# A change to a kernel

A Trainium2 kernel in raw Bass. Each change is traced through the code before it is run; then its result is given, and at the end why.

## The inputs

From the reference program:

~~~python
kernel_name = 'mk_gnn_preln_d2_gnn_r8_5acd78'
~~~

The reference program's inputs, by name, type and shape:

~~~text
x: float32 [12500, 64]
src: int32 [212500]
dst: int32 [212500]
edge_attr_16: float32 [212500, 16]
edge_type_8: int32 [212500]
L0_gnn_edge_matrix: float32 [8, 4096]
L0_gnn_w_ih: float32 [192, 64]
L0_gnn_w_hh: float32 [192, 64]
L0_gnn_b_ih: float32 [192]
L0_gnn_b_hh: float32 [192]
L1_gnn_W_att1: float32 [144, 144]
L1_gnn_b_att1: float32 [144]
L1_gnn_W_att2: float32 [1, 144]
L1_gnn_b_att2: float32 [1]
L1_gnn_W_lin: float32 [64, 64]
L1_gnn_b_lin: float32 [64]
L1_gnn_W_ih: float32 [192, 64]
L1_gnn_b_ih: float32 [192]
L1_gnn_W_hh: float32 [192, 64]
L1_gnn_b_hh: float32 [192]
~~~

## The kernel

This version passes the check below. Parts that the changes do not touch are left out, as marked.

~~~python
import concourse.bass as bass
from concourse import mybir
from contextlib import ExitStack
P = 128
N_NODES = 12500
N_EDGES = 212500
HID = 64
ATTR = 16
TYPES = 8
GATES = 3 * HID
H1 = 2 * HID + ATTR
BANK = 512
N_WIN = -(-N_NODES // P)
NW = 4 * -(-N_WIN // 4)
# ... lines 15 to 18 left out
TILES = SLOTS // P
# ... lines 20 to 23 left out
NS = 4
BODY = GV * NS
VISITS = BODY * -(-(-(-N_EDGES // P) + N_WIN - 1) // BODY)
LOOPS = VISITS // BODY
CS = 6
# ... lines 29 to 37 left out
REC0 = 2
# ... lines 39 to 43 left out
PARTS = 3
PW = PARTS * H1 // 2
# ... lines 46 to 48 left out
BIAS = BIAS0 + HID + GATES + HID
# ... lines 50 to 53 left out
EPS = 1.0e-5
# ... lines 55 to 60 left out
STREAMS = 4
HALVES = 2
R_STEP = HALVES * 4 + 1
STREAM_TILES = TILES // (STREAMS * HALVES)
RANK_LOOPS = STREAM_TILES // NS
G_LOOPS = NW // 4
G_PAIRS = 10
PAIR_LOOPS = NW // 2 // G_PAIRS
H_SLOTS = 5
# ... lines 70 to 75 stand in the diff
        self.eng, self.sem = eng, sem
        self.base = self.k = self.i = self.per = 0
    def body(self, i, per):
        if not self.per:
            self.base += self.k
        self.i, self.per, self.k = i, per, 0
    def end_body(self):
        assert self.k == self.per, (self.k, self.per)
        self.k = 0
    def end_loop(self, n):
        self.base += n * self.per
        self.i = self.per = self.k = 0
# ... lines 88 to 93 left out
    def link(self, ins):
        self.need(self.do(ins))
def first(i):
    return isinstance(i, int) and i == 0
def build(nc, x, src, dst, attr, etype, edge_matrix, w_ih0, w_hh0, b_ih0, b_hh0,
          w_att1, b_att1, w_att2, b_att2, w_lin, b_lin, w_ih1, b_ih1, w_hh1, b_hh1, out):
    f32, i32, bf16, u16 = mybir.dt.float32, mybir.dt.int32, mybir.dt.bfloat16, mybir.dt.uint16
    ALU = mybir.AluOpType
    ACT = mybir.ActivationFunctionType
    AX = mybir.AxisListType
    ENG = mybir.EngineType
    ds = bass.ds
# ... lines 106 to 108 left out
    def sem(name):
        return ctx.enter_context(nc.semaphore(name))
# ... lines 111 to 121 left out
    with ctx:
# ... lines 123 to 126 left out
        p_d = dram("src_part", [P, NW * PW])
        xs_d = dram("x_kept", [P, NW * HID])
        h_d = dram("h_kept", [P, NW * HID])
        h0T_d = dram("h0_turned", [HID, NW * P])
        hT_d = dram("h_turned", [HID, NW * P])
# ... lines 132 to 134 left out
        xs = wide[:, 0:NW * HID].rearrange("p (w k) -> p w k", k=HID)
# ... lines 136 to 147 left out
        RING = 8700
        ring = sb("ring", [P, RING])
        ident = sb("ident", [P, P])
        iota = sb("iota", [P, P])
        ones = sb("ones", [P, P])
# ... lines 153 to 155 left out
        small = sb("small", [P, 512])
        zeros = sb("zeros", [P, 3 * ATTR])
        AT = sb("AT", [P, TYPES * HID])
        wst0 = sb("wst0", [P, HID + GATES])
# ... lines 160 to 162 left out
        wab = sb("wab", [P, 2 * H1])
# ... lines 164 to 172 left out
        eps_t = sb("eps_t", [P, 1])
# ... lines 174 to 186 left out
        seed = sb("seed", [P, HALVES * STREAMS, P])
        dbc = sb("dbc", [P, P])
        unsorted = sb("unsorted", [1, 1], i32)
        before = sb("before", [P, 1], i32)
        out_of_order = sb("out_of_order", [P, 1])
        at = [0]
        def part(t, n, limit):
            at[0] += n
            assert at[0] <= limit, at[0]
            return t[:, at[0] - n:at[0]]
# ... lines 197 to 208 left out
        src_T = scan
        swin_T = part(big, COLS // 2, NW * H1).bitcast(bf16)
        q_tab = big.rearrange("p (w j) -> p w j", j=H1)
# ... lines 212 to 233 left out
        h0m = ring[:, 6780:6780 + H_SLOTS * 2 * P].rearrange("p (s u n) -> p s u n", s=H_SLOTS, u=2)
        at[0] = 0
# ... lines 236 to 244 left out
        place_T = ring[:, 5100:5100 + TILES]
        at[0] = 0
# ... lines 247 to 254 left out
        at[0] = 0
# ... lines 256 to 262 left out
        C_mp = part(ring, CS * GV * PARTS // 2, RING).bitcast(bf16).rearrange("p (s u k) -> p s u k", s=CS, u=GV)
        C_raw, C_s, C_r, C_tm, C_pen, C_mo, C_mr, C_df, C_cr, C_mg, C_z, C_d, C_p = (marks(CS) for _ in range(13))
        C_zero, C_step = part(ring, GV, RING), part(ring, GV, RING)
        C_mn = part(ring, 1 + CS * GV, RING)
        at[0] = 0
        C_V = groups(h[:, :, :].rearrange("p w k -> p (w k)"), CS, ROW, NW * HID)
# ... lines 269 to 279 stand in the diff
        G_t = pairs(2 * HID)
        G_n, G_u, G_v, G_d, G_e = (pairs(HID) for _ in range(5))
        G_c = pairs(2 * HID)
        hm = big[:, 0:NW * P].rearrange("p (w n) -> p w n", n=P)
        has = part(ring, NW, RING)
# ... lines 285 to 287 left out
        bank = [banks[:, j * BANK:(j + 1) * BANK] for j in range(8)]
# ... lines 289 to 291 left out
        def by_window(j):
            return banks[:, j * BANK:(j + 2) * BANK].rearrange("p (u n) -> p u n", u=2)
        def two(b, k):
            return b[:, 0:2 * k].rearrange("p (u k) -> p u k", u=2)
        block = ctx.enter_context(nc.Block())
        own = {e: sem(f"{e}_step") for e in ("dve", "pool")}
        turns = {e: sem(f"{e}_turns") for e in ("dve", "pool", "pe", "act")}
        w_split, w_out, w_back, at_sub = sem("w_split"), sem("w_out"), sem("w_back"), sem("at_sub")
        r_T, r_c = sem("r_T"), sem("r_c")
        a_idx, s_is, s_kl, s_seed = sem("a_idx"), sem("s_is"), sem("s_kl"), sem("s_seed")
# ... lines 302 to 308 stand in the diff
        s_flagp, s_flag = sem("s_flagp"), sem("s_flag")
        d_step, d_attr, d_ready, d_sc, d_free, d_sent, d_back, d_ids = (
            sem(f"d_{k}") for k in ("step", "attr", "ready", "sc", "free", "sent", "back", "ids"))
        t_st, t_keep, a_g = sems("t_st", 2), sems("t_keep", 2), sems("a_g", NS)
# ... lines 313 to 323 stand in the diff
        b_pad, b_padout, b_sent = sem("b_pad"), sem("b_padout"), sem("b_sent")
        c_add, c_mn, c_N, c_kl, c_S, c_St, c_STc, c_pre, c_sp, c_pt, c_pc, c_MKt, c_df, c_cr, c_mg, c_d, c_p, c_W, c_ag, c_acc = (
            sem(f"c_{k}") for k in ("add", "mn", "N", "kl", "S", "St", "STc", "pre", "sp", "pt", "pc", "MKt", "df", "cr", "mg", "d", "p", "W", "ag", "acc"))
        c_raw, c_s, c_mm = sem("c_raw"), sem("c_s"), sem("c_mm")
# ... lines 328 to 335 stand in the diff
        N_CINIT = 8
        X_LOADS = [16, 32] + [0] * (CS - 2)
        H0_LOADS = [X_LOADS[j] + (16 * (NW // 2 // H_SLOTS) if j < H_SLOTS else 0) for j in range(CS)]
        C_LOADS = [H0_LOADS[j] + 16 * GV * C_LOOPS for j in range(CS)]
        def turn(eng, name):
            eng.sem_inc(turns[name], 1)
# ... lines 342 to 381 left out
        def run_ticks(eng, tick, depth, ch=None, per=0, ns=NS, loops=LOOPS):
            def body(i, slots, alive):
                for s in slots:
                    tick(i, s, {k: ((s - k) % ns, i if s >= k else i - 1) for k in range(depth) if alive(s, k)})
            def straight(i, slots, alive):
                body(i, slots, alive)
                if ch:
                    ch.base, ch.k = ch.base + ch.k, 0
            straight(0, range(ns), lambda s, k: s >= k)
            straight(1, range(ns), lambda s, k: True)
            if ch:
                ch.base -= 2 * per
            with eng.Fori(2, loops) as i:
                if ch:
                    ch.body(i, per)
                body(i, range(ns), lambda s, k: True)
                if ch:
                    ch.end_body()
            if ch:
                ch.end_loop(loops)
            straight(loops, range(depth - 1), lambda s, k: s < k)
        def written_out(tick, depth, n):
            for k in range(n + depth - 1):
                tick(k, {d: k - d for d in range(depth) if 0 <= k - d < n})
        def loop(eng, n, body, start=0):
            if start == 0:
                body(0)
                start = 1
            with eng.Fori(start, n) as i:
                body(i)
        def after(eng, s, t, j, back=0, slots=NS, incs=1):
# ... lines 413 to 415 left out
        def after_c(eng, s, t, j, back=0, incs=1):
            after(eng, s, t, j, back, CS, incs)
        def after_g(eng, s, t, j, back=0, incs=1):
            after(eng, s, t, j, back, G_PAIRS, incs)
        def after2(eng, s, t, j, back=0, incs=1):
            after(eng, s, t, j, back, 2, incs)
        @block.sync
        def _(sp):
# ... lines 424 to 476 left out
            def load_blocks(i):
                for j in range(2):
                    if not first(i):
                        sp.wait_ge(at_T, i * 2 * PARTS)
                    sp.dma_start(A_at[:, j, :].rearrange("p (t k) -> p t k", k=ATTR),
                                 at_src[ds(i * 2 + j, 1)].rearrange("a p t k -> (a p) t k")).then_inc(at_in[j], 16)
# ... lines 483 to 511 stand in the diff
                for s in range(NS):
                    r = regs(ENG.SP, wfirst, i * NS + s, TILES - GV, 1)
                    if not first(i):
                        sp.wait_ge(b_sc[s], 16 * GV * i)
                    sp.dma_start(B_at[:, s, :, :], attrT_t[ds(r[0], GV), :, :].rearrange("t k p -> k t p")).then_inc(b_in[s], 16)
            for k in range(EARLY):
                loop(sp, 4 * (k + 1), load_attrT, 4 * k)
# ... lines 519 to 525 stand in the diff
            sp.wait_ge(b_sent, 1)
            sp.wait_ge(b_padout, 32)
            sp.dma_start(wide[:, NW * HID:N_WIN * PW], p_d[:, NW * HID:N_WIN * PW]).then_inc(p_back, 16)
            sp.wait_ge(s_vtab, 2)
            def load_rows(i):
                for s in range(CS):
                    r = regs(ENG.SP, wtile, i * C_BODY + s * GV, TILES - 1)
                    after_c(sp, c_W, s, i, CS)
                    for u in range(GV):
                        sp.dma_start(C_V[:, s, u, :], tile_of(rows_t, r[u])).then_inc(c_in[s], 16)
            loop(sp, C_LOOPS, load_rows)
            n_w = 2 * G_PAIRS
            def back(c):
                sp.dma_start(hm[0:HID, c * n_w:(c + 1) * n_w, :].rearrange("p w n -> p (w n)"), hT_d[:, c * n_w * P:(c + 1) * n_w * P]).then_inc(c_in[c], 16)
                sp.dma_start(wide[:, c * n_w * HID:(c + 1) * n_w * HID], xs_d[:, c * n_w * HID:(c + 1) * n_w * HID]).then_inc(c_in[c], 16)
            def h_back(c):
                sp.dma_start(h[:, c * n_w:(c + 1) * n_w, :].rearrange("p w k -> p (w k)"), h_d[:, c * n_w * HID:(c + 1) * n_w * HID]).then_inc(c_in[c], 16)
# ... lines 543 to 548 left out
            for c in range(2, PAIR_LOOPS):
                back(c)
# ... lines 551 to 557 stand in the diff
            sp.wait_ge(s_final, 16 * (PAIR_LOOPS + 1))
        @block.gpsimd
        def _(pool):
# ... lines 561 to 563 left out
            g.memset(ones[:, :], 1.0).then_inc(s_const, 1)
            ch.link(g.memset(ident[:, :], 0.0))
            g.memset(eps_t[:, :], EPS).then_inc(s_const, 1)
# ... lines 567 to 599 left out
            def gather(i):
                for b in range(KEPT // GV):
# ... lines 602 to 607 left out
                    turn(pool, "pool")
                    for u in range(GV):
                        g.indirect_dma_start(
# ... lines 611 to 623 stand in the diff
                    after(pool, b_row, s, i, incs=2)
                    after(pool, b_pos, s, i, incs=2)
                    turn(pool, "pool")
# ... lines 627 to 692 left out
        def _(act):
# ... lines 694 to 703 left out
            for j, (_, n, _, outs) in enumerate(turned):
                for (lo, hi), to in outs:
                    a.copy(to, bank[j // 4][lo:hi, (j % 4) * P:(j % 4) * P + n]).then_inc(s_wcopied, 1)
# ... lines 707 to 713 stand in the diff
                for m in range(0, BLOCKS, 4):
                    c = min(4, BLOCKS - m)
                    last = a.copy(to[:, m:m + c, :], four(bank[4 + m // 4], P)[:, 0:c])
                last.then_inc(r_c, 1)
            std(1, slice(0, FIRST_W))
# ... lines 719 to 742 left out
            def pick(i, k=None):
                for s in range(NS):
# ... lines 745 to 749 left out
                    if k is not None and s < PARTS:
                        for j in range(2):
                            act.wait_ge(at_T, k * 2 * PARTS + 2 * s + j + 1)
                            if not first(k):
                                act.wait_ge(at_st[j * PARTS + s], 16 * k)
                            a.copy(A_atT[:, j, s, :], bank[6 + j][:, 0:P]).then_inc(at_cp, 1)
                        c = [n for n, pair in enumerate(PAIRS) if pair[0] == s]
                        for j in range(2):
                            act.wait_ge(at_cp, k * 2 * PARTS + 2 * s + j + 1)
                            act.dma_start(at_dst[ds(k * 2 + j, 1), :, c[0]:c[-1] + 1, :].rearrange("b q c p -> (b q) c p"),
                                          A_atT[:, j, s, :].unsqueeze(1).to_broadcast([P, len(c), P])).then_inc(at_st[j * PARTS + s], 16)
            pick(0)
            pick(1, 0)
# ... lines 763 to 801 stand in the diff
                    after(act, b_DT, s, i)
                    after(act, b_hr, s, i, NS)
                    a.copy(B_DT[:, s, :, :], four(bank_b[s % 2], P)).then_inc(b_DTc, 1)
# ... lines 805 to 815 left out
            def tick(i, s, stages):
# ... lines 817 to 835 left out
                if 0 in stages:
                    after_c(act, c_St, s, i)
                    after_c(act, c_mm, s, i, CS)
                    a.activation(C_STb[:, s, :, :], four(bank_b[0], P), ACT.Identity, bias=ones[:, 0:1], scale=-1.0).then_inc(c_STc, 1)
                if 2 in stages:
# ... lines 841 to 843 left out
                    a.copy(C_PT[0:PARTS * GV, t % 2, :], bank_b[1][0:PARTS * GV, 0:P]).then_inc(c_pc, 1)
            run_ticks(act, tick, 5, None, 0, CS, C_LOOPS)
# ... lines 846 to 862 stand in the diff
            mm = nc.tensor.matmul
            tr = nc.tensor.transpose
            pe.wait_ge(s_const, N_CONST)
            pe.wait_ge(s_w, 16 * N_WDMA)
            for j, (t, n, end, _) in enumerate(turned):
                tr(bank[j // 4][0:end, (j % 4) * P:(j % 4) * P + n], t, ident[0:n, 0:n]).then_inc(s_wT, 1)
            pe.wait_ge(s_wcopied, WCOPIES)
            mm(bank[5][:, 0:GATES], raw_lin, whh1T[:, :], start=True, stop=True).then_inc(s_fold, 1)
            pe.wait_ge(s_h, 1)
# ... lines 872 to 969 left out
            def rest(i, s):
# ... lines 971 to 1002 left out
            with pe.Fori(COUNT_LOOPS, COUNT_LOOPS + RANK_LOOPS) as i:
                sums0(i, True, True)
            with pe.Fori(COUNT_LOOPS + RANK_LOOPS, TILE_LOOPS) as i:
                sums0(i, True)
            with pe.Fori(TILE_LOOPS, LOOPS) as i:
# ... lines 1008 to 1053 stand in the diff
                    after(pe, b_D, s, i)
                    after(pe, b_DTc, s, i, 2)
                    for u in range(GV):
                        last = tr(bank_b[s % 2][:, u * P:(u + 1) * P], B_D[:, s, u, :], ident_b[:, :])
# ... lines 1058 to 1130 left out
            run_ticks(pe, tick, 6, None, 0, CS, C_LOOPS)
            pe.wait_ge(n_ones, 1)
            def update1(k, stages):
# ... lines 1134 to 1156 stand in the diff
            v = nc.vector
            ch = Chain(dve, own["dve"])
# ... lines 1159 to 1161 left out
            v.memset(xs[:, N_WIN - 1:NW, :], 0.0).then_inc(s_padded, 1)
            v.memset(before[:, :], 0).then_inc(s_padded, 1)
            v.memset(raw_lin, 0.0).then_inc(s_padded, 1)
            v.memset(wab[HID:P, :], 0.0).then_inc(s_padded, 1)
            v.memset(AT[HID:P, :], 0.0).then_inc(s_padded, 1)
            v.memset(t_hT[HID:P, :, :, :], 0.0).then_inc(s_padded, 1)
            v.memset(wst0[0:HID, 0:HID], 0.0).then_inc(s_padded, 1)
            v.memset(wst0[HID:P, GATES:BIAS0], 0.0).then_inc(s_padded, 1)
# ... lines 1170 to 1192 stand in the diff
            dve.wait_ge(c_in[1], X_LOADS[1])
            normalise(2, slice(FIRST_W, NW))
            def count(c, ids, out, w):
                c.link(v.tensor_scalar(out, ids, iota[:, ds(w, 1)], None, ALU.is_equal, ALU.add, accum_out=cnt[:, ds(w, 1)]))
# ... lines 1197 to 1221 left out
            total = brow[:, 0:BIAS]
# ... lines 1223 to 1449 left out
            def candidate(j, t, gates, sT, sV):
                after_g(dve, sT, t, j)
                ch.link(v.scalar_tensor_tensor(G_u[:, t % 2, :, :], G_t[:, t % 2, :, 0:HID], 1.0, gates[:, :, GATES:4 * HID], ALU.add, ALU.mult))
                v.scalar_tensor_tensor(G_v[:, t % 2, :, :], G_u[:, t % 2, :, :], 0.5, gates[:, :, 0:HID], ALU.mult, ALU.add).then_inc(sV, 1)
            def mix(j, t, hid, sN):
                after_g(dve, sN, t, j)
# ... lines 1456 to 1494 stand in the diff
                for s in range(NS):
                    r = regs(ENG.DVE, wtile, i * BODY + s * GV, TILES - 1)
                    kl = kl_all[:, ds(i * BODY + s * GV, GV)]
                    after(dve, b_DT, s, i, NS)
                    v.tensor_tensor(B_D[:, s, :, :], iota_b[:, :].unsqueeze(1).to_broadcast([P, GV, P]),
# ... lines 1500 to 1505 left out
                    ch.link(v.scalar_tensor_tensor(B_sh[:, s, :], B_rec[:, s, :, 1], -BIG, B_in[:, s, :], ALU.add, ALU.mult))
                    if not first(i):
                        dve.wait_ge(b_sc[s], 16 * GV * i)
                    v.tensor_copy(B_row[:, s, :, ROW_SRC], B_rec[:, s, :, 0]).then_inc(b_pos, 1)
                    v.tensor_scalar(B_pos[:, s, :], B_sh[:, s, :], BIG, None, ALU.add).then_inc(b_pos, 1)
# ... lines 1511 to 1517 stand in the diff
            visit_table(1)
            v.memset(acc[:, :, :], 0.0).then_inc(c_init, 1)
            v.memset(sel, 0.0).then_inc(c_init, 1)
            dve.wait_ge(c_init, 2)
            v.tensor_copy(sel[0:PARTS * GV, :].rearrange("p (u n) -> p u n", u=GV),
                          sel_a[:, :].unsqueeze(2).to_broadcast([PARTS * GV, GV, P])).then_inc(c_init, 1)
            v.memset(C_PT, 0.0).then_inc(c_init, 1)
            v.memset(wbase_all[:, 0:1], -float(P)).then_inc(c_init, 1)
# ... lines 1526 to 1599 left out
            ch.link(v.tensor_scalar(tmp_w, has, -1.0, 1.0, ALU.mult, ALU.add))
            ch.link(v.tensor_tensor(tmp_w, tmp_w, acc[:, :, HID], ALU.add))
            ch.link(v.memset(G_c[:, :, :, 0:HID], 0.0))
            v.reciprocal(rden, tmp_w).then_inc(n_ones, 1)
            dve.wait_ge(n_ones, 1)
# ... lines 1605 to 1624 stand in the diff
        'L1_gnn_W_lin', 'L1_gnn_b_lin', 'L1_gnn_W_ih', 'L1_gnn_b_ih', 'L1_gnn_W_hh', 'L1_gnn_b_hh']
_OUTS = [((12500, 64), 'float32')]
# ... lines 1627 to 1643 left out
~~~

## The check

Each version is built for the chip and then run in the instruction-level simulator with its race detector on. The run must end, and the outputs must be finite and agree with the reference within bounds. A version can fail by a data race, a semaphore race, a deadlock, NaN or inf, wrong values, a read of memory that it has not written, or a refusal by the build. The simulator fills memory that was never written with NaN and refuses most reads of bytes that still belong to an earlier tile.

## Change 1, to the kernel above

~~~diff
--- before.py
+++ after.py
@@ -70,6 +70,13 @@
 FIRST_W = 20
 T_PAIRS = NW // 2
 AT_SQRT, AT_FLAG, AT_COUNTS, AT_SORT, AT_TURN, AT_BOUND = 7, 13, 16, 19, (22, 24), (27, 30, 32)
+G_GROUP = 5
+N_GROUPS = NW // 2 // G_GROUP
+G_NORM = (G_GROUP + 1, G_GROUP + 2, G_GROUP + 3, G_GROUP + 4)
+G_LAG = 2 * G_GROUP + 1
+G_SLOTS = NW // 2 + G_LAG + 2
+G_STORE = G_LAG + 5
+RSQRT_BITS = 0x5f3759df
 ROWS_A = 16 * ((P - 1) // 16)
 class Chain:
     def __init__(self, eng, sem):
@@ -269,11 +276,11 @@
         spare = acc_flat
         at[0] = 0
         recs1 = part(spare, TILES * 2, NW * HID).rearrange("p (t k) -> p t k", k=2)
-        P_in = part(spare, 4 * HID, NW * HID).rearrange("p (s u k) -> p s u k", s=2, u=2)
-        P_hT = part(spare, 4 * P, NW * HID).rearrange("p (s u k) -> p s u k", s=2, u=2)
-        at[0] = 0
-        P_out = part(ring, 4 * PW, RING).bitcast(bf16).rearrange("p (s u a k) -> p s u a k", s=2, u=2, a=PARTS)
-        P_rest = part(ring, 4 * H1, RING).rearrange("p (s u k) -> p s u k", s=2, u=2)
+        P_hT = [t.rearrange("p (u k) -> p u k", u=2) for t in (AT[:, 0:2 * P], AT[:, 2 * P:4 * P])]
+        P_out = seed[:, :, :].rearrange("p j n -> p (j n)")[:, 0:4 * PW].bitcast(bf16).rearrange("p (s u a k) -> p s u a k", s=2, u=2, a=PARTS)
+        P_raw = ring[:, 2304:2304 + 4 * H1].rearrange("p (s u k) -> p s u k", s=2, u=2)
+        P_rest = ring[:, 8190:8190 + 2 * H1].rearrange("p (u k) -> p u k", u=2)
+        G_sq = ring[:, 3072:3072 + 4 * G_GROUP * HID].rearrange("p (b w k) -> p b w k", b=2, k=HID)
         at[0] = 0
         def pairs(n):
             return part(ring, 4 * n, RING).rearrange("p (s u n) -> p s u n", s=2, u=2)
@@ -302,7 +309,7 @@
         r_H, r_mm, r_pos = sem("r_H"), sem("r_mm"), sem("r_pos")
         s_const, s_padded, s_ids, s_w, s_attr = (sem(f"s_{k}") for k in ("const", "padded", "ids", "w", "attr"))
         s_wT, s_wcopied = sem("s_wT"), sem("s_wcopied")
-        s_var, s_std, s_h = sem("s_var"), sem("s_std"), sem("s_h")
+        s_var, s_std, s_h, s_sq = sem("s_var"), sem("s_std"), sem("s_h"), sem("s_sq")
         s_kA = sem("s_kA")
         s_iotav = sem("s_iotav")
         s_cnt, s_tot, s_cc, s_vsums, s_vcols, s_vtab = (sem(f"s_{k}") for k in ("cnt", "tot", "cc", "vsums", "vcols", "vtab"))
@@ -313,11 +320,11 @@
         b_in, b_sc, c_in = sems("b_in", NS), sems("b_sc", NS), sems("c_in", CS)
         at_in, at_st = sems("at_in", 2), sems("at_st", 2 * PARTS)
         at_T, at_cp, s_constb = sem("at_T"), sem("at_cp"), sem("s_constb")
-        p_h, p_ones, p_T, p_Tc, p_mm, p_q, p_p, p_back = (sem(f"p_{k}") for k in ("h", "ones", "T", "Tc", "mm", "q", "p", "back"))
+        p_ones, p_raw, p_T, p_Tc, p_mm, p_q, p_p, p_back = (sem(f"p_{k}") for k in ("ones", "raw", "T", "Tc", "mm", "q", "p", "back"))
         p_st = sems("p_st", 2)
         t_T, t_Tc, t_mm, t_cp = (sem(f"t_{k}") for k in ("T", "Tc", "mm", "cp"))
         s_bd, s_bp = sem("s_bd"), sem("s_bp")
-        n_in, s_fold = sem("g1_in"), sem("s_fold")
+        n_in, s_fold, s_dev = sem("g1_in"), sem("s_fold"), sem("s_dev")
         a_D, a_mm = sem("a_D"), sem("a_mm")
         a_acc, a_zero, a_done = sem("a_acc"), sem("a_zero"), sem("a_done")
         b_D, b_pos, b_DT, b_DTc, b_hr, b_row = (sem(f"b_{k}") for k in ("D", "pos", "DT", "DTc", "hr", "row"))
@@ -328,8 +335,7 @@
         kept = sem("kept")
         c_init, c_new, c_pen = sem("c_init"), sem("c_new"), sem("c_pen")
         g_T, g_Tc, g_mm, g_t, g_v, g_n, g_x = (sem(f"g0_{k}") for k in ("T", "Tc", "mm", "t", "v", "n", "x"))
-        n_c, n_T, n_Tc, n_mm, n_t, n_v, n_n, n_x = (
-            sem(f"g1_{k}") for k in ("c", "T", "Tc", "mm", "t", "v", "n", "x"))
+        n_c = sem("g1_c")
         n_ones, s_final = sem("n_ones"), sem("s_final")
         N_CONST = 8
         N_CONSTB = 11
@@ -483,29 +489,32 @@
             loop(sp, AT_LOOPS, load_blocks)
             for b in range(2):
                 sp.wait_ge(t_keep[b], 32 * (T_PAIRS // 2))
-            def load_h0T(i):
-                for t in range(G_PAIRS):
-                    if not (first(i) and t < H_SLOTS):
-                        sp.wait_ge(g_mm, i * G_PAIRS + t - H_SLOTS + 1)
-                    sp.dma_start(h0m[0:HID, t % H_SLOTS, :, :].rearrange("p u n -> p (u n)"),
-                                 h0T_d[:, ds((i * G_PAIRS + t) * 2 * P, 2 * P)]).then_inc(c_in[t % H_SLOTS], 16)
-            loop(sp, PAIR_LOOPS, load_h0T)
-            def store_p(i):
-                for s in range(2):
-                    after2(sp, p_p, s, i)
-                    sp.dma_start(p_d[:, ds((i * 2 + s) * 2 * PW, 2 * PW)],
-                                 P_out[:, s, :, :, :].rearrange("p u a k -> p (u a k)").bitcast(f32)).then_inc(p_st[s], 16)
-                    sp.dma_start(hT_d[:, ds((i * 2 + s) * 2 * P, 2 * P)],
-                                 P_hT[0:HID, s, :, :].rearrange("p u k -> p (u k)")).then_inc(p_st[s], 16)
-            sp.wait_ge(g_x, 2 * G_LOOPS)
+            for k in range(NW // 2 + G_STORE):
+                if k < NW // 2:
+                    if k >= H_SLOTS:
+                        sp.wait_ge(g_mm, k - H_SLOTS + 1)
+                    sp.dma_start(h0m[0:HID, k % H_SLOTS, :, :].rearrange("p u n -> p (u n)"),
+                                 h0T_d[:, k * 2 * P:(k + 1) * 2 * P]).then_inc(c_in[k % H_SLOTS], 16)
+                j = k - G_LAG - 3
+                if 0 <= j < NW // 2:
+                    sp.wait_ge(p_Tc, j + 1)
+                    sp.dma_start(hT_d[:, j * 2 * P:(j + 1) * 2 * P],
+                                 P_hT[j % 2][0:HID, :, :].rearrange("p u k -> p (u k)")).then_inc(t_keep[j % 2], 16)
+                j = k - G_STORE
+                if j >= 0:
+                    sp.wait_ge(p_p, j + 1)
+                    sp.dma_start(p_d[:, j * 2 * PW:(j + 1) * 2 * PW],
+                                 P_out[:, j % 2, :, :, :].rearrange("p u a k -> p (u a k)").bitcast(f32)).then_inc(p_st[j % 2], 16)
+            for b in range(2):
+                sp.wait_ge(t_keep[b], 16 * (T_PAIRS + G_LOOPS))
+            sp.wait_ge(g_x, NW // 2)
             sp.dma_start(xs_d[:, :], wide[:, 0:NW * HID]).then_inc(kept, 16)
-            sp.wait_ge(s_h, 3)
+            sp.wait_ge(s_h, 2 + N_GROUPS)
             sp.dma_start(h_d[:, :], h[:, :, :].rearrange("p w k -> p (w k)")).then_inc(kept, 16)
             sp.wait_ge(b_pad, 3)
             sp.dma_start(rows_d[N_EDGES:N_EDGES + 3 * P, :].rearrange("(p a) k -> p (a k)", a=3),
                          padrows.rearrange("p a k -> p (a k)")).then_inc(b_padout, 16)
             sp.dma_start(rows_d[N_EDGES + 3 * P:SLOTS, :], padrows[0:N_PAD - 3 * P, 0, :]).then_inc(b_padout, 16)
-            loop(sp, G_LOOPS, store_p)
             for stored in at_st:
                 sp.wait_ge(stored, 16 * AT_LOOPS)
             def load_attrT(i):
@@ -519,7 +528,7 @@
                 if k == 0:
                     sp.wait_ge(kept, 32)
                     for s in range(2):
-                        sp.wait_ge(p_st[s], 32 * G_LOOPS)
+                        sp.wait_ge(p_st[s], 16 * G_LOOPS)
                 c = slice(k * NW * HID // EARLY, (k + 1) * NW * HID // EARLY)
                 sp.dma_start(wide[:, c], p_d[:, c]).then_inc(p_back, 16)
             loop(sp, LOOPS, load_attrT, 4 * EARLY)
@@ -551,7 +560,7 @@
                 h_back(c)
             x_out = out[0:whole, :].rearrange("(w p) f -> p w f", p=P)
             for c in range(PAIR_LOOPS):
-                sp.wait_ge(n_x, (c + 1) * G_PAIRS)
+                sp.wait_ge(g_x, NW // 2 + (c + 1) * G_PAIRS)
                 k = slice(c * n_w, min((c + 1) * n_w, N_WIN - 1))
                 sp.dma_start(x_out[:, k, :], xs[:, k, :]).then_inc(s_final, 16)
             sp.dma_start(out[whole:N_NODES, :], xs[0:LAST_NODES, N_WIN - 1, :]).then_inc(s_final, 16)
@@ -611,13 +620,6 @@
                             out=A_g[:, b * GV + u, :], out_offset=None, in_=table[:, :],
                             in_offset=bass.IndirectOffsetOnAxis(ap=A_idx[:, s, u:u + 1], axis=0)).then_inc(a_g[s], 16)
             loop(pool, TILES // KEPT, gather)
-            pool.wait_ge(s_h, 3)
-            def copy_h2(i):
-                for s in range(2):
-                    after2(pool, p_T, s, i, 2)
-                    turn(pool, "pool")
-                    g.tensor_copy(P_in[:, s, :, :], h[:, ds(i * 4 + s * 2, 2), :]).then_inc(p_h, 1)
-            loop(pool, G_LOOPS, copy_h2)
             pool.wait_ge(b_padout, 32)
             def send(i):
                 for s in range(NS):
@@ -707,7 +709,7 @@
             act.wait_ge(s_const, N_CONST)
             def std(k, w):
                 act.wait_ge(s_var, k)
-                a.activation(small[:, NW + w.start:NW + w.stop], small[:, w], ACT.Sqrt, bias=eps_t[:, :]).then_inc(s_std, 1)
+                a.activation(small[:, NW + w.start:NW + w.stop], small[:, w], ACT.Sqrt, bias=eps_t[:, :], scale=1.0 / HID).then_inc(s_std, 1)
             def copy_plane(k):
                 to = (src_T, idx_all)[k].rearrange("q (p j) -> q j p", j=BLOCKS)
                 act.wait_ge(r_T, k + 1)
@@ -763,39 +765,47 @@
             with act.Fori(2, AT_LOOPS) as i:
                 pick(i, i - 1)
             pick(None, AT_LOOPS - 1)
-            def update0(i, s, stages):
-                if 0 in stages:
-                    after_g(act, g_T, s, i)
-                    after_g(act, g_mm, s, i, H_SLOTS)
-                    a.copy(h0m[HID:P, s % H_SLOTS, :, :], two(bank[s % 2], P)[HID:P]).then_inc(g_Tc, 1)
-                if 2 in stages:
-                    t, j = stages[2]
-                    after_g(act, g_v, t, j)
-                    a.activation(G_n[:, t % 2, :, :], G_v[:, t % 2, :, :], ACT.Tanh).then_inc(g_n, 1)
-                if 1 in stages:
-                    t, j = stages[1]
-                    after_g(act, g_mm, t, j)
-                    after_g(act, g_x, t, j, 2)
-                    a.activation(G_t[:, t % 2, :, :], two(bank[2 + t % 2], 4 * HID)[:, :, HID:GATES], ACT.Tanh, scale=0.5).then_inc(g_t, 1)
-            run_ticks(act, update0, 3, None, 0, G_PAIRS, PAIR_LOOPS)
-            act.wait_ge(s_var, 3)
-            a.activation(small[:, NW:2 * NW], small[:, 0:NW], ACT.Sqrt, bias=eps_t[:, :]).then_inc(s_std, 1)
-            act.wait_ge(p_ones, 1)
-            act.wait_ge(r_pos, R_STEP * RANK_LOOPS)
-            a.copy(recs1[:, :, 0], src_T).then_inc(r_c, 1)
-            a.copy(recs1[:, :, 1], place_T).then_inc(r_c, 1)
-            act.wait_ge(r_c, 2 * REC0)
-            def tables1(i):
-                for s in range(2):
-                    after2(act, p_T, s, i)
-                    after2(act, p_mm, s, i, 2)
-                    if not first(i):
-                        act.wait_ge(p_st[s], 32 * i)
-                    a.copy(P_hT[0:HID, s, :, :], two(bank[s], P)[0:HID]).then_inc(p_Tc, 1)
-                for s in range(2):
-                    after2(act, p_mm, s, i)
-                    a.copy(q_tab[:, ds(i * 4 + s * 2, 2), :], two(bank[4 + s], H1)).then_inc(p_q, 1)
-            loop(act, G_LOOPS, tables1)
+            T = NW // 2
+            for k in range(G_SLOTS):
+                if k < T:
+                    act.wait_ge(g_T, k + 1)
+                    if k >= H_SLOTS:
+                        act.wait_ge(g_mm, k - H_SLOTS + 1)
+                    a.copy(h0m[HID:P, k % H_SLOTS, :, :], two(bank[k % 2], P)[HID:P]).then_inc(g_Tc, 1)
+                if 2 <= k < T + 2:
+                    act.wait_ge(g_v, k - 1)
+                    a.activation(G_n[:, k % 2, :, :], G_v[:, k % 2, :, :], ACT.Tanh).then_inc(g_n, 1)
+                if 1 <= k < T + 1:
+                    j = k - 1
+                    act.wait_ge(g_mm, j + 1)
+                    if j >= 2:
+                        act.wait_ge(g_x, j - 1)
+                    a.activation(G_t[:, j % 2, :, :], two(bank[2 + j % 2], 4 * HID)[:, :, HID:GATES], ACT.Tanh, scale=0.5).then_inc(g_t, 1)
+                if k == T + 1:
+                    act.wait_ge(r_pos, R_STEP * RANK_LOOPS)
+                    a.copy(recs1[:, :, 0], src_T).then_inc(r_c, 1)
+                    a.copy(recs1[:, :, 1], place_T).then_inc(r_c, 1)
+                    act.wait_ge(r_c, 2 * REC0)
+                g, step = divmod(k - G_NORM[1], G_GROUP)
+                if 0 <= g < N_GROUPS and step == 0:
+                    act.wait_ge(s_dev, g + 1)
+                    if g >= 2:
+                        act.wait_ge(s_var, 2 + g - 1)
+                    a.activation(G_sq[:, g % 2, :, :], h[:, 2 * g * G_GROUP:2 * (g + 1) * G_GROUP, :], ACT.Square).then_inc(s_sq, 1)
+                j = k - G_LAG
+                if 0 <= j < T:
+                    act.wait_ge(p_T, j + 1)
+                    if j >= 2:
+                        act.wait_ge(p_mm, j - 1)
+                        act.wait_ge(t_keep[j % 2], 16 * (T_PAIRS + j // 2))
+                    a.copy(P_hT[j % 2][0:HID, :, :], two(bank[4], P)[0:HID]).then_inc(p_Tc, 1)
+                j = k - G_LAG - 1
+                if 0 <= j < T:
+                    act.wait_ge(p_mm, j + 1)
+                    if j >= 2:
+                        act.wait_ge(p_p, j - 1)
+                    a.copy(q_tab[:, 2 * j:2 * j + 2, :], by_window(5)[:, :, H1:2 * H1]).then_inc(p_q, 1)
+                    a.copy(P_raw[:, j % 2, :, :], by_window(5)[:, :, 0:H1]).then_inc(p_raw, 1)
             act.wait_ge(b_pad, 3)
             def rows(i, s, stages):
                 if 0 in stages:
@@ -846,17 +856,17 @@
             act.wait_ge(n_ones, 1)
             def update1(i, s, stages):
                 if 0 in stages:
-                    after_g(act, n_T, s, i)
-                    a.copy(hm[HID:P, ds((i * G_PAIRS + s) * 2, 2), :], two(bank[s % 2], P)[HID:P]).then_inc(n_Tc, 1)
+                    after_g(act, g_T, s, i + PAIR_LOOPS)
+                    a.copy(hm[HID:P, ds((i * G_PAIRS + s) * 2, 2), :], two(bank[s % 2], P)[HID:P]).then_inc(g_Tc, 1)
                 if 2 in stages:
                     t, j = stages[2]
-                    after_g(act, n_v, t, j)
-                    a.activation(G_n[:, t % 2, :, :], G_v[:, t % 2, :, :], ACT.Tanh).then_inc(n_n, 1)
+                    after_g(act, g_v, t, j + PAIR_LOOPS)
+                    a.activation(G_n[:, t % 2, :, :], G_v[:, t % 2, :, :], ACT.Tanh).then_inc(g_n, 1)
                 if 1 in stages:
                     t, j = stages[1]
-                    after_g(act, n_mm, t, j)
-                    after_g(act, n_x, t, j, 2)
-                    a.activation(G_t[:, t % 2, :, :], by_window(2 + 2 * (t % 2))[:, :, HID:GATES], ACT.Tanh, scale=0.5).then_inc(n_t, 1)
+                    after_g(act, g_mm, t, j + PAIR_LOOPS)
+                    after_g(act, g_x, t, j + PAIR_LOOPS, 2)
+                    a.activation(G_t[:, t % 2, :, :], by_window(2 + 2 * (t % 2))[:, :, HID:GATES], ACT.Tanh, scale=0.5).then_inc(g_t, 1)
             run_ticks(act, update1, 3, None, 0, G_PAIRS, PAIR_LOOPS)
         @block.tensor
         def _(pe):
@@ -1008,46 +1018,45 @@
                 sums0(i)
             pe.wait_ge(a_done, 1)
             pe.wait_ge(w_back, 16 * (1 + PARTS))
-            def update0(k, stages):
-                if 0 in stages:
+            T = NW // 2
+            pe.wait_ge(p_ones, 2)
+            for k in range(G_SLOTS):
+                if k < T:
                     if k >= 2:
                         pe.wait_ge(g_Tc, k - 1)
                     for u in range(2):
                         w = (2 * k + u) * (HID + 1)
                         last = tr(bank[k % 2][:, u * P:(u + 1) * P], acc_mem[:, w:w + 2 * HID], ident[:, :])
                     last.then_inc(g_T, 1)
-                if 1 in stages:
-                    k = stages[1]
-                    pe.wait_ge(g_Tc, k + 1)
-                    pe.wait_ge(c_in[k % H_SLOTS], X_LOADS[k % H_SLOTS] + 16 * (k // H_SLOTS + 1))
-                    if k >= 2:
-                        pe.wait_ge(g_x, k - 1)
+                j = k - 1
+                if 0 <= j < T:
+                    pe.wait_ge(g_Tc, j + 1)
+                    pe.wait_ge(c_in[j % H_SLOTS], X_LOADS[j % H_SLOTS] + 16 * (j // H_SLOTS + 1))
+                    if j >= 2:
+                        pe.wait_ge(g_x, j - 1)
                     for u in range(2):
-                        b = bank[2 + k % 2][:, u * 4 * HID:(u + 1) * 4 * HID]
+                        b = bank[2 + j % 2][:, u * 4 * HID:(u + 1) * 4 * HID]
                         mm(b, ones_b[:, :], bias3[:, 0:BIAS0], start=True, stop=False)
-                        last = mm(b, h0m[:, k % H_SLOTS, u, :], wst0[:, :], start=False, stop=True)
+                        last = mm(b, h0m[:, j % H_SLOTS, u, :], wst0[:, :], start=False, stop=True)
                     last.then_inc(g_mm, 1)
-            written_out(update0, 2, NW // 2)
-            pe.wait_ge(p_ones, 1)
-            def tables1(i):
-                for s in range(2):
-                    after2(pe, p_Tc, s, i, 2)
-                    after2(pe, p_h, s, i)
-                    turn(pe, "pe")
+                j = k - G_LAG
+                if 0 <= j < T:
+                    pe.wait_ge(s_h, 2 + j // G_GROUP + 1)
+                    if j >= 1:
+                        pe.wait_ge(p_Tc, j)
                     for u in range(2):
-                        last = tr(bank[s][0:HID, u * P:(u + 1) * P], P_in[:, s, u, :], ident[:, :])
+                        last = tr(bank[4][0:HID, u * P:(u + 1) * P], h[:, 2 * j + u, :], ident[:, :])
                     last.then_inc(p_T, 1)
-                for s in range(2):
-                    after2(pe, p_Tc, s, i)
-                    after2(pe, p_q, s, i, 2)
-                    after2(pe, p_p, s, i, 2)
+                j = k - G_LAG - 1
+                if 0 <= j < T:
+                    pe.wait_ge(p_Tc, j + 1)
+                    if j >= 1:
+                        pe.wait_ge(p_raw, j)
                     for u in range(2):
-                        mm(bank[2 + s][:, u * H1:(u + 1) * H1], P_hT[:, s, u, :], wab[:, 0:H1], start=True, stop=True)
-                        last = mm(bank[4 + s][:, u * H1:(u + 1) * H1], P_hT[:, s, u, :], wab[:, H1:2 * H1], start=True, stop=True)
+                        last = mm(bank[5 + u][:, 0:2 * H1], P_hT[j % 2][:, u, :], wab[:, :], start=True, stop=True)
                     last.then_inc(p_mm, 1)
-            loop(pe, G_LOOPS, tables1)
-            pe.wait_ge(p_q, 2 * G_LOOPS)
-            pe.wait_ge(p_p, 2 * G_LOOPS)
+            pe.wait_ge(p_q, NW // 2)
+            pe.wait_ge(p_p, NW // 2)
             pe.wait_ge(w_back, 16 * (1 + PARTS))
             def rows(i, s, stages):
                 if 0 in stages:
@@ -1134,23 +1143,23 @@
                 if 0 in stages:
                     pe.wait_ge(n_c, k + 1)
                     if k >= 2:
-                        pe.wait_ge(n_Tc, k - 1)
+                        pe.wait_ge(g_Tc, NW // 2 + k - 1)
                     for u in range(2):
                         last = tr(bank[k % 2][:, u * P:(u + 1) * P], G_c[:, k % 2, u, :], ident[:, :])
-                    last.then_inc(n_T, 1)
+                    last.then_inc(g_T, 1)
                 if 1 in stages:
                     k = stages[1]
                     if k % G_PAIRS == 0:
                         c = k // G_PAIRS
                         pe.wait_ge(c_in[c], C_LOADS[c] + 48)
-                    pe.wait_ge(n_Tc, k + 1)
+                    pe.wait_ge(g_Tc, NW // 2 + k + 1)
                     if k >= 2:
-                        pe.wait_ge(n_x, k - 1)
+                        pe.wait_ge(g_x, NW // 2 + k - 1)
                     for u in range(2):
                         b = bank[2 + 2 * (k % 2) + u]
                         mm(b[:, 0:BIAS - BIAS0], ones_b[:, :], bias3[:, BIAS0:BIAS], start=True, stop=False)
                         last = mm(b[:, 0:BIAS - BIAS0], hm[:, 2 * k + u, :], wst1[:, :], start=False, stop=True)
-                    last.then_inc(n_mm, 1)
+                    last.then_inc(g_mm, 1)
             written_out(update1, 2, NW // 2)
         @block.vector
         def _(dve):
@@ -1170,23 +1179,24 @@
             v.memset(wst1[0:HID, GATES:BIAS0 + HID], 0.0).then_inc(s_padded, 1)
             v.memset(wst1[HID:P, 0:HID], 0.0).then_inc(s_padded, 1)
             v.memset(bias3[:, :], 0.0).then_inc(s_padded, 1)
+            def per_row(t, n):
+                return t.unsqueeze(2).to_broadcast([P, n, HID])
+            def deviations(w, total, n):
+                ch.link(v.scalar_tensor_tensor(h[:, w, :], per_row(total, n), -1.0 / HID, xs[:, w, :], ALU.mult, ALU.add))
+            def scaled(w, std, n):
+                ch.link(v.reciprocal(std, std))
+                v.scalar_tensor_tensor(h[:, w, :], h[:, w, :], 0.0, per_row(std, n), ALU.max, ALU.mult).then_inc(s_h, 1)
             def normalise(k, w):
                 n = w.stop - w.start
                 flat = slice(w.start * HID, w.stop * HID)
                 sq = acc_flat[:, flat].rearrange("p (w k) -> p w k", k=HID)
                 var, std, mean = (small[:, j * NW + w.start:j * NW + w.stop] for j in range(3))
-                def bc(t):
-                    return t.unsqueeze(2).to_broadcast([P, n, HID])
                 ch.link(v.tensor_reduce(mean, xs[:, w, :], AX.X, ALU.add))
-                ch.link(v.tensor_scalar(mean, mean, 1.0 / HID, None, ALU.mult))
-                ch.link(v.tensor_tensor(h[:, w, :], xs[:, w, :], bc(mean), ALU.subtract))
+                deviations(w, mean, n)
                 ch.link(v.tensor_tensor(sq, h[:, w, :], h[:, w, :], ALU.mult))
-                ch.link(v.tensor_reduce(var, sq, AX.X, ALU.add))
-                v.tensor_scalar(var, var, 1.0 / HID, None, ALU.mult).then_inc(s_var, 1)
+                v.tensor_reduce(var, sq, AX.X, ALU.add).then_inc(s_var, 1)
                 dve.wait_ge(s_std, k)
-                ch.link(v.reciprocal(std, std))
-                ch.link(v.tensor_tensor(h[:, w, :], h[:, w, :], bc(std), ALU.mult))
-                v.tensor_scalar(h[:, w, :], h[:, w, :], 0.0, None, ALU.max).then_inc(s_h, 1)
+                scaled(w, std, n)
             dve.wait_ge(c_in[0], X_LOADS[0])
             normalise(1, slice(0, FIRST_W))
             dve.wait_ge(s_padded, N_PADDED)
@@ -1456,39 +1466,65 @@
                 ch.link(v.tensor_tensor(G_d[:, t % 2, :, :], hid, G_n[:, t % 2, :, :], ALU.subtract))
                 ch.link(v.scalar_tensor_tensor(G_e[:, t % 2, :, :], G_t[:, t % 2, :, HID:2 * HID], 1.0, G_d[:, t % 2, :, :], ALU.add, ALU.mult))
                 ch.link(v.scalar_tensor_tensor(G_d[:, t % 2, :, :], G_e[:, t % 2, :, :], 0.5, G_n[:, t % 2, :, :], ALU.mult, ALU.add))
-            def update0(i, s, stages):
-                if 1 in stages:
-                    t, j = stages[1]
-                    w = ds((j * G_PAIRS + t) * 2, 2)
-                    mix(j, t, h[:, w, :], g_n)
-                    v.tensor_tensor(xs[:, w, :], xs[:, w, :], G_d[:, t % 2, :, :], ALU.add).then_inc(g_x, 1)
-                if 0 in stages:
-                    candidate(i, s, two(bank[2 + s % 2], 4 * HID), g_t, g_v)
-            run_ticks(dve, update0, 2, ch, G_PAIRS * 4, G_PAIRS, PAIR_LOOPS)
-            dve.wait_ge(g_x, 2 * G_LOOPS)
-            normalise(3, slice(0, NW))
-            dve.wait_ge(s_h, 3)
-            ch.link(v.memset(P_hT[HID:P, :, :, :], 0.0))
-            v.memset(P_hT[HID:HID + 1, :, :, :], 1.0).then_inc(p_ones, 1)
+            for t in P_hT:
+                v.memset(t[HID:HID + 1, :, :], 1.0).then_inc(p_ones, 1)
+            def norm_group(g, step):
+                n = 2 * G_GROUP
+                w = slice(g * n, (g + 1) * n)
+                var, std, total = (small[:, j * NW + w.start:j * NW + w.stop] for j in range(3))
+                if step == 0:
+                    ch.link(v.tensor_reduce(total, xs[:, w, :], AX.X, ALU.add))
+                    v.scalar_tensor_tensor(h[:, w, :], per_row(total, n), -1.0 / HID, xs[:, w, :], ALU.mult, ALU.add).then_inc(s_dev, 1)
+                if step == 2:
+                    dve.wait_ge(s_sq, g + 1)
+                    v.tensor_reduce(var, G_sq[:, g % 2, :, :], AX.X, ALU.add).then_inc(s_var, 1)
+                    dve.wait_ge(s_var, 2 + g + 1)
+                    ch.link(v.tensor_scalar(var, var, 1.0 / HID, EPS, ALU.mult, ALU.add))
+                    ch.link(v.tensor_scalar(std.bitcast(i32), var.bitcast(i32), 1, None, ALU.arith_shift_right))
+                    ch.link(v.tensor_scalar(std.bitcast(i32), std.bitcast(i32), -1.0, float(RSQRT_BITS), ALU.mult, ALU.add))
+                    for turn_no in range(3):
+                        ch.link(v.scalar_tensor_tensor(total, std, -0.5, var, ALU.mult, ALU.mult))
+                        ch.link(v.tensor_tensor(total, total, std, ALU.mult))
+                        m = v.scalar_tensor_tensor(std, total, 1.5, std, ALU.add, ALU.mult)
+                        if turn_no < 2:
+                            ch.link(m)
+                    m.then_inc(s_std, 1)
+                if step == 3:
+                    dve.wait_ge(s_std, 2 + g + 1)
+                    v.scalar_tensor_tensor(h[:, w, :], h[:, w, :], 0.0, per_row(std, n), ALU.max, ALU.mult).then_inc(s_h, 1)
+            T = NW // 2
+            for k in range(G_SLOTS):
+                if 1 <= k < T + 1:
+                    j = k - 1
+                    w = slice(2 * j, 2 * j + 2)
+                    mix(j // G_PAIRS, j % G_PAIRS, h[:, w, :], g_n)
+                    v.tensor_tensor(xs[:, w, :], xs[:, w, :], G_d[:, j % 2, :, :], ALU.add).then_inc(g_x, 1)
+                if k < T:
+                    candidate(k // G_PAIRS, k % G_PAIRS, two(bank[2 + k % 2], 4 * HID), g_t, g_v)
+                for step, lag in enumerate(G_NORM):
+                    g, rest = divmod(k - lag, G_GROUP)
+                    if 0 <= g < N_GROUPS and rest == 0:
+                        if step == 0:
+                            dve.wait_ge(g_x, (g + 1) * G_GROUP)
+                        norm_group(g, step)
+                j = k - G_LAG - 2
+                if 0 <= j < T:
+                    t = j % 2
+                    po = [P_out[:, t, :, i, :] for i in range(PARTS)]
+                    dve.wait_ge(p_raw, j + 1)
+                    if j >= 1:
+                        dve.wait_ge(p_p, j)
+                    if j >= 2:
+                        dve.wait_ge(p_st[t], 16 * (j // 2))
+                    ch.link(v.tensor_copy(po[0], P_raw[:, t, :, :]))
+                    ch.link(v.tensor_tensor(P_rest, P_raw[:, t, :, :], po[0], ALU.subtract))
+                    ch.link(v.tensor_copy(po[1], P_rest))
+                    v.tensor_tensor(po[2], P_rest, po[1], ALU.subtract).then_inc(p_p, 1)
             dve.wait_ge(r_c, 2 * REC0)
             v.memset(B_row[:, :, :, ROW_ONE:ROW], 1.0).then_inc(b_pad, 1)
             v.memset(padrows, 0.0).then_inc(b_pad, 1)
             dve.wait_ge(b_pad, 2)
             v.memset(padrows[:, :, ROW_SRC], float(PAD_KEY)).then_inc(b_pad, 1)
-            def tables1(i):
-                ch.body(i, 2 * 3)
-                for s in range(2):
-                    after2(dve, p_mm, s, i)
-                    if not first(i):
-                        dve.wait_ge(p_st[s], 32 * i)
-                    po = [P_out[:, s, :, k, :] for k in range(PARTS)]
-                    ch.link(v.tensor_copy(po[0], two(bank[2 + s], H1)))
-                    ch.link(v.tensor_tensor(P_rest[:, s, :, :], two(bank[2 + s], H1), po[0], ALU.subtract))
-                    ch.link(v.tensor_copy(po[1], P_rest[:, s, :, :]))
-                    v.tensor_tensor(po[2], P_rest[:, s, :, :], po[1], ALU.subtract).then_inc(p_p, 1)
-                ch.end_body()
-            loop(dve, G_LOOPS, tables1)
-            ch.end_loop(G_LOOPS)
             dve.wait_ge(s_constb, N_CONSTB)
             def rows(i):
                 ch.body(i, (3 + GV) * NS)
@@ -1511,7 +1547,7 @@
                 ch.end_body()
             dve.wait_ge(b_pad, 3)
             for s in range(2):
-                dve.wait_ge(p_st[s], 32 * G_LOOPS)
+                dve.wait_ge(p_st[s], 16 * G_LOOPS)
             loop(dve, LOOPS, rows)
             ch.end_loop(LOOPS)
             dve.wait_ge(b_sent, 1)
@@ -1605,20 +1641,20 @@
             def update1(i, s, stages):
                 if 0 in stages:
                     w = ds((i * G_PAIRS + s) * 2, 2)
-                    after_g(dve, n_T, s, i, 2)
+                    after_g(dve, g_T, s, i + PAIR_LOOPS, 2)
                     v.tensor_tensor(G_c[:, s % 2, :, HID:], acc[:, w, 0:HID], rden[:, w].unsqueeze(2).to_broadcast([P, 2, HID]),
                                     ALU.mult).then_inc(n_c, 1)
                 if 3 in stages:
                     t, j = stages[3]
                     w = ds((j * G_PAIRS + t) * 2, 2)
-                    mix(j, t, by_window(2 + 2 * (t % 2))[:, :, 4 * HID:5 * HID], n_n)
+                    mix(j + PAIR_LOOPS, t, by_window(2 + 2 * (t % 2))[:, :, 4 * HID:5 * HID], g_n)
                     after_g(dve, n_in, t, j)
                     ch.link(v.tensor_tensor(G_e[:, t % 2, :, :], G_d[:, t % 2, :, :], h[:, w, :], ALU.subtract))
                     ch.link(v.tensor_tensor(G_d[:, t % 2, :, :], G_e[:, t % 2, :, :], has[:, w].unsqueeze(2).to_broadcast([P, 2, HID]), ALU.mult))
-                    v.tensor_tensor(xs[:, w, :], xs[:, w, :], G_d[:, t % 2, :, :], ALU.add).then_inc(n_x, 1)
+                    v.tensor_tensor(xs[:, w, :], xs[:, w, :], G_d[:, t % 2, :, :], ALU.add).then_inc(g_x, 1)
                 if 2 in stages:
                     t, j = stages[2]
-                    candidate(j, t, by_window(2 + 2 * (t % 2)), n_t, n_v)
+                    candidate(j + PAIR_LOOPS, t, by_window(2 + 2 * (t % 2)), g_t, g_v)
             run_ticks(dve, update1, 4, ch, G_PAIRS * 6, G_PAIRS, PAIR_LOOPS)
 _INS = ['x', 'src', 'dst', 'edge_attr_16', 'edge_type_8', 'L0_gnn_edge_matrix', 'L0_gnn_w_ih', 'L0_gnn_w_hh',
         'L0_gnn_b_ih', 'L0_gnn_b_hh', 'L1_gnn_W_att1', 'L1_gnn_b_att1', 'L1_gnn_W_att2', 'L1_gnn_b_att2',
~~~

### Trace

1. Hunks in order.
- Constants: G_GROUP 5, N_GROUPS 10, G_NORM (6,7,8,9), G_LAG 11, G_SLOTS 63, G_STORE 16. NW=100, T=50.
- Buffers: P_hT moves into `AT`, P_out into `seed`, P_raw/P_rest/G_sq into `ring`; P_in goes.
- Semaphores: s_sq, s_dev, p_raw added; p_h and most n_* dropped in favour of g_*.
- SP: one unrolled load/store loop; p_st halves; t_keep reused.
- Pool: copy_h2 removed.
- ACT: `scale=1.0 / HID` in std; one unrolled loop; recs1 copied at k=51.
- PE: unrolled loop, banks 4, 5, 6 for the tables.
- DVE: normalise rewritten; norm_group; table split inside the loop.
- update1 waits offset by PAIR_LOOPS.

2. Spaces. 4*PW = 864 of seed's 1024 columns. P_hT takes 256+256 of AT's 512. The G_ buffers sum to 512+5*256+512 = 2304, so P_raw is ring 2304..2880 and G_sq 3072..4352. N_PAD between 384 and 512 gives TILES 1664, so place_T is 5100..6764. h0m is 6780..8060 and P_rest 8190..8478, under 8700. None of these overlap. Whether an attr buffer with DMAs in flight (A_atT) lies in ring 2304..4352 is in left-out lines.

3. Who writes P_hT rows 64..127? `v.memset(AT[HID:P, :], 0.0)` zeroes them at the start, and `v.memset(t[HID:HID+1, :, :], 1.0)` sets row 64, two increments met by `pe.wait_ge(p_ones, 2)`. ACT fills rows 0..63 before p_Tc. Every row is written before the matmul. Old readers of AT and seed belong to earlier stages; their exact lines are left out.

4. normalise. total is now the raw sum, and deviations computes total*(-1/64)+xs. var is the sum of squares; Sqrt takes scale 1/64 and bias EPS. `scaled` gives max(dev,0)*rstd, equal to relu(dev*rstd) for positive rstd. s_var, s_std and s_h still reach 2.

5. Newton. var becomes var/64+EPS, at least 1e-5. The int32 shift is on raw bits. The next tensor_scalar runs in fp32, as the Trainium skill says of the Vector engine, exact only below 2^24, so the magic guess is off by some tens of low bits; that is a relative error near 2^-17, small beside the guess's own 3.4%. Three rounds y*(1.5-0.5*v*y*y) reduce it to fp32 rounding. `total` is linked before each read, and the last m raises s_std, awaited at step 3. Values hold.

6. Group timing. Step 0 of group g is DVE slot 5g+6, with g_x at least 5g+5 and mix on windows up to 10g+9 done. Group 0: slot 6. Group 9: slot 51, with g_x=50. ACT squares at 5g+7 after s_dev g+1. Reuse of G_sq for g=2 waits s_var 3, the reduce of group 0. Correct. DVE reduces at 5g+8 after s_sq g+1 and overwrites h at 5g+9, after Square has read it. PE transposes j=5g at slot 5g+11 after s_h 2+g+1.

7. P pipeline. PE rewrites bank 4 for j after p_Tc j. ACT rewrites P_hT[j%2] after p_mm j-1 (matmul j-2 finished) and t_keep 16*(50+j//2). For j=2 that is 816: the first stage's 800 plus store 0. Last, j=49: 16*74; final SP wait 1200 = 16*75. SP passes 800 before it adds any, so the counts cannot mix.

8. Banks 5 and 6: by_window(5) is both banks, 288 columns each, inside 512. ACT copies q, then raw; PE waits only p_raw. Can the q copy still be reading? The Trainium skill states that ScalarE's queue is strict FIFO and that PE alone pulls anything ahead. This still rests on completion order; copy_plane also attaches one increment to the last of several ACT copies, which the passing code relies on. The q copy is issued first, so no overlap is found.

9. P_raw[j%2] is rewritten after p_p j-1, the split of j-2. DVE's single P_rest is rewritten after p_p j. P_out[t] is rewritten after p_st 16*(j//2); j=2 needs 16. Each parity has 25 stores, 400, matching 16*G_LOOPS at both later waits. Only one store per parity is in flight.

10. Does a cycle exist? DVE slot k mixes j=k-1, needing g_n from ACT slot k+1. ACT slot k+1 first needs g_T k+2, from PE slot k+1, whose transpose waits g_Tc k (ACT slot k-1), behind PE slot k's matmul needing g_x k-2 (DVE slot k-2). Earlier, so open. DVE's candidate k needs g_t from ACT slot k+1, which needs g_mm k+1 from PE slot k+1 and g_x k-1 from DVE slot k-1. Open. At ACT slot 5g+7 the square waits on DVE slot 5g+6, whose g_n and g_t come earlier in the same ACT slot. Open.

11. Store side: ACT slot m waits for hT store m-13, issued at SP k=m+1. SP there needs g_mm m-3, p_Tc m-12 (ACT slot m-2), and before it p_p m-15 at k=m (DVE slot m-3). All earlier than ACT slot m. DVE slot m-1 waits for store m-16 at SP k=m, needing p_p m-15 only. No cycle. The tail runs: ACT's p_q for j=49 is slot 61, DVE's split slot 62, SP's last store k=65.

12. recs1 overlays acc_flat. ACT writes it at k=51, after `act.wait_ge(g_T, k + 1)` at k=49 showed all 50 pairs of accumulator transposes done. The old normalise(3) scratch in acc_flat is gone. r_c still reaches 4 for DVE. That closes.

13. q_tab is now written from slot 12 in `big`, where swin_T lay. Engine users of the ranking stage precede p_mm through PE's order and s_h through DVE's. The removed Pool link p_h also ordered Pool, yet its gathers are consumed through a_g before the sums end. acc_mem's placement is left out.

14. update1 reuse: g_T, g_Tc, g_mm, g_t, g_v, g_n and g_x each end at 50, and `i + PAIR_LOOPS` adds 10*5. Back-waits at j=5, t=0 ask 49, already true. Final SP waits 60..100. Each keeps its old incrementing engine. s_std passes from ACT to DVE after DVE itself waited for 2.

15. Chain: straight-line links only raise k, and the next `ch.body` adds k to base. Old per-loop counts left with their loops. b_pad now follows the whole DVE loop, so padrows and B_row are written later than before; stores of P_out read seed, a separate tensor. SP's b_pad wait comes after all p_d stores are issued, so no block. The removed Pool wait leaves `b_padout` as its gate.

16. Weighing. No printed line gives a fault. The riskiest new access is ACT overwriting P_hT in AT while the hT store reads it; `act.wait_ge(t_keep[j % 2], 16 * (T_PAIRS + j // 2))` closes it. The remaining risk is a race in unprinted ring or big layouts. The forecast is that the version passes.

Verdict before the run: it passes the check (chance of passing: 75 in 100).

### Result

The version passed the check. It also gave the right result on a Trainium2 chip.

## Why change 1 passed

A near version failed with a semaphore race:

~~~text
SemaphoreRace: Activation (I-5246) waits for semaphore $150 t_keep0 >= 816, which can be met by SP (I-590) (incremented it to 816) and also by SP (I-598) (incremented it to 832): on hardware the wait may pass after either.
~~~

From that version to this one (the hunks that bear on the fault; 3 others are left out):

~~~diff
--- before.py
+++ after.py
@@ -277,6 +277,5 @@
         at[0] = 0
         recs1 = part(spare, TILES * 2, NW * HID).rearrange("p (t k) -> p t k", k=2)
-        P_hT = [t.rearrange("p (u k) -> p u k", u=2) for t in
-                (AT[:, 0:2 * P], AT[:, 2 * P:4 * P], ring[:, 1792:1792 + 2 * P], ring[:, 1792 + 2 * P:1792 + 4 * P])]
+        P_hT = [t.rearrange("p (u k) -> p u k", u=2) for t in (AT[:, 0:2 * P], AT[:, 2 * P:4 * P])]
         P_out = seed[:, :, :].rearrange("p j n -> p (j n)")[:, 0:4 * PW].bitcast(bf16).rearrange("p (s u a k) -> p s u a k", s=2, u=2, a=PARTS)
         P_raw = ring[:, 2304:2304 + 4 * H1].rearrange("p (s u k) -> p s u k", s=2, u=2)
@@ -501,5 +500,5 @@
                     sp.wait_ge(p_Tc, j + 1)
                     sp.dma_start(hT_d[:, j * 2 * P:(j + 1) * 2 * P],
-                                 P_hT[j % 4][0:HID, :, :].rearrange("p u k -> p (u k)")).then_inc(t_keep[j % 2], 16)
+                                 P_hT[j % 2][0:HID, :, :].rearrange("p u k -> p (u k)")).then_inc(t_keep[j % 2], 16)
                 j = k - G_STORE
                 if j >= 0:
@@ -797,8 +796,8 @@
                 if 0 <= j < T:
                     act.wait_ge(p_T, j + 1)
-                    if j >= 4:
-                        act.wait_ge(p_mm, j - 3)
-                        act.wait_ge(t_keep[j % 2], 16 * (T_PAIRS + (j - 4) // 2 + 1))
-                    a.copy(P_hT[j % 4][0:HID, :, :], two(bank[4], P)[0:HID]).then_inc(p_Tc, 1)
+                    if j >= 2:
+                        act.wait_ge(p_mm, j - 1)
+                        act.wait_ge(t_keep[j % 2], 16 * (T_PAIRS + j // 2))
+                    a.copy(P_hT[j % 2][0:HID, :, :], two(bank[4], P)[0:HID]).then_inc(p_Tc, 1)
                 j = k - G_LAG - 1
                 if 0 <= j < T:
~~~

The rule comes from the message: a wait must not be one that an increment it did not count can also meet, unless that increment is ordered after the wait or after the increments that the wait counted. The Trainium skill agrees. DMAs in flight on one semaphore can fill its count with their separate engine completions, so it asks for one semaphore per in-flight slot.

The tightest place is `t_keep`, reused for the `hT_d` stores. ACT's copy for j=2 waits `16 * (T_PAIRS + j // 2)` = 816, met by store 0. Store 2 is behind `sp.wait_ge(p_Tc, j + 1)` = 3, and ACT raises `p_Tc` to 3 only after it has passed 816. Each parity thus has one of these stores in flight, and store 2 can only raise `t_keep[0]` to 832 after the wait.

The near version had four `P_hT` slots on two semaphores. Copy 2 waited for no store; the first wait was at j=4, for `16 * (T_PAIRS + (j - 4) // 2 + 1)` = 816. SP could issue store 2 once `p_Tc` reached 3, before ACT passed that wait. The message's I-590 (816) and I-598 (832) are then stores 0 and 2, I-598 being issued with nothing ordering it after the wait or after store 0's increment. Two slots with `j % 2` restore one store per semaphore. The near version on a chip: not run.

The trace in hindsight. The forecast was right. Step 7 decided it, with its 816 and the passed 800, and step 16 named the same wait. Neither states what keeps store j from mixing with store j-2 on `t_keep`: the `p_Tc` gate on SP. Step 9 claims one store per parity only for `p_st`, so the race risk is closed in part.

Step 11 is false in "needing p_p m-15 only": SP at k=m also waits `g_mm` m-4 (while k < 50) and `p_Tc` m-13, the latter raised in ACT slot m-3. These are earlier too, so no cycle follows.

Steps 2, 3, 12 and 13 rested on left-out layouts and readers. The pass settles their doubts about races in `ring`, `AT`, `seed` and `big` for the simulator; the chip run shows a right result.

To carry over. When a change alters the number of buffer slots fed to DMA stores, check that no wait on their semaphore can also be met by a store that it does not count, by finding the wait that holds back the next store on it until the consumer has passed its wait for the previous one, or until the previous one has completed.
